# Stacked graph attention layers with ranked neighbour lists and gathered rows

A Trainium2 kernel in Tile, and a series of changes to it. Each change is traced through the code, then its result is given.

The kernel runs a stack of graph attention layers over 26 row tiles of up to 128 nodes, split by `SETS` into sets of 4, 7, 9 and 6 tiles. In `sparse0`, `neighbours` turns adjacency rows into index lists: sync loads pieces, scalar converts them, tensor fills `v` banks in PSUM, vector scans and sorts them, and `note` stores lists whose rows are then ranked by neighbour count. `targets` and `sources` project node rows into the DRAM tiles `table_d` and `own_d`, and GpSimd gathers neighbour rows in parts of up to four, which are scored, weighted and summed in PSUM. Actions are queued by part number with `at_step` and `once_placed`, while Tile orders producers, consumers and slot reuse. `dense0` computes the first layer without lists, and `layers` holds the layers that follow.

## The inputs

The reference program's inputs, by name, type and shape:

~~~text
x: float32 [3327, 256]
adj: int32 [3327, 3327]
L0_gnn_W_src_w: float32 [256, 256]
L0_gnn_W_src_b: float32 [256]
L0_gnn_W_tgt_w: float32 [256, 256]
L0_gnn_W_tgt_b: float32 [256]
L0_gnn_a_w: float32 [256]
L1_gnn_W: float32 [256, 256]
L1_gnn_a: float32 [512]
L2_gnn_W_fc: float32 [256, 256]
L2_gnn_b_fc: float32 [256]
L2_gnn_w_att: float32 [512]
L2_gnn_b_att: float32 []
L3_gnn_t: float32 []
L3_gnn_W1: float32 [4, 256, 64]
L3_gnn_a1: float32 [4, 128]
L3_gnn_W2: float32 [4, 256, 64]
L3_gnn_a2: float32 [4, 128]
~~~

## The kernel

This version passes the check below. Parts that the changes do not touch are left out, as marked.

~~~python
from contextlib import ExitStack
import concourse.bass as bass
import concourse.tile as tile
from concourse import mybir
from concourse.masks import make_identity
from concourse._compat import with_exitstack
F32 = mybir.dt.float32
BF16 = mybir.dt.bfloat16
I32 = mybir.dt.int32
U32 = mybir.dt.uint32
U16 = mybir.dt.uint16
AF = mybir.ActivationFunctionType
ALU = mybir.AluOpType
AX = mybir.AxisListType
PSUM = bass.MemoryType.PSUM
DRAM = bass.MemoryType.DRAM
P = 128
BANK = 512
SLOPE = 0.2
EPS = 1e-5
BIG = 1e30
KMAX = 56
FIRST = 3
BASE = 4096
SETS = (4, 7, 9, 6)
LEVELS = {
    4: (56, 37, 33, 29),
    6: (56, 39, 35, 33, 30, 27),
    7: (56, 39, 36, 34, 32, 29, 27),
    9: (56, 40, 37, 35, 33, 32, 30, 28, 26),
}
FAR = 1e6
ROW = 260
AT_X = 257
AT_TGT = 513
OWN = 773
@with_exitstack
def gat_stack(
    ctx: ExitStack,
    tc: tile.TileContext,
    x: bass.AP,
    x_t: bass.AP,
    adj: bass.AP,
    adj_t: bass.AP,
    w_src_t: bass.AP,
    b_src: bass.AP,
# ... lines 47 to 60 left out
):
# ... lines 62 to 68 left out
    def rows_of(it):
        return min(P, n - it * P)
    ctx.enter_context(nc.allow_non_contiguous_dma(reason="biases as columns, weights by heads"))
    const = ctx.enter_context(tc.tile_pool(name="const", bufs=1))
    nodes = ctx.enter_context(tc.tile_pool(name="nodes", bufs=1))
    small = ctx.enter_context(tc.tile_pool(name="small", bufs=4))
    dram = ctx.enter_context(tc.tile_pool(name="dram", bufs=1, space=DRAM))
    ident = const.tile([P, P], F32, name="ident")
    make_identity(nc, ident)
    minus_half = const.tile([P, 1], F32, name="minus_half")
    nc.vector.memset(minus_half, -0.5)
    h = [nodes.tile([P, dim], F32, name=f"h{it}") for it in range(nt)]
    at_d = dram.tile([nt * P, n], BF16, name="at_d")
    assert n <= BASE
    table_d = dram.tile([n + 1, ROW], F32, name="table_d")
    EARLY = sum(SETS[:-1])
    w1 = const.tile([P, kc, dim + 2], F32, name="w1")
    feats_d = dram.tile([EARLY * P, dim + 2], F32, name="feats_d")
    rate1_d, *rate3_d = [
        [
            dram.tile([nh * (nt // 4 + (b < nt % 4)), P], F32, name=f"rate{x}{b}_d")
# ... lines 90 to 92 left out
    ]
    def copy_rows(engine, dst, src):
        rows = dst.shape[0]
        whole = rows // 16 * 16
        for lo, hi in ((0, whole), (whole, rows)):
            if lo < hi:
                engine.dma_start(dst[lo:hi], src[lo:hi])
    def load_weight(work, src, extra, name):
        t = work.tile([P, kc, dim + extra], F32, tag="weight", name=name)
        nc.sync.dma_start(t[:, :, :dim], src.rearrange("(c p) f -> p c f", p=P))
        return t
    def load_row(work, src, name, tag=None):
        size = src.shape[0]
        if tag is None:
            t = work.tile([P, size], F32, tag="row_" + name, name=name, bufs=1)
        else:
            t = work.tile([P, size], F32, tag=tag, name=name, bufs=4)
        nc.sync.dma_start(
            t, bass.AP(tensor=src.tensor, offset=src.offset, ap=[[0, P], [1, size]])
        )
        return t
    def load_column(const, src, name):
        t = const.tile([P, kc], F32, name=name)
        nc.sync.dma_start(t, src.rearrange("(c p) -> p c", p=P))
        return t
    def dots(work, dst, weight, row, nh):
        for c in range(kc):
            t = work.tile([P, dim], F32, tag="spread", name="dots", bufs=4)
# ... lines 121 to 124 left out
    def attend(it, prob, proj, pool, psum, acc, col, width, copies):
        pn = rows_of(it)
        for g, j0 in enumerate(range(0, nt, 4)):
            js = range(j0, min(j0 + 4, nt))
            ptp = psum.tile([P, 4, P], F32, tag="tp", name="ptp")
            pt = pool.tile([P, 4, P], F32, tag="pt", name="pt", bufs=3)
# ... lines 131 to 155 left out
    def norm(dst, y, pn):
        stats = small.tile([P, nc.vector.BN_STATS_DIM], F32, tag="stats", name="stats")
        nc.vector.bn_stats(stats[:pn], y)
        mv = small.tile([P, nc.vector.BN_AGGR_DIM], F32, tag="mv", name="mv")
        nc.vector.bn_aggr(mv[:pn], stats[:pn])
        rstd = small.tile([P, 1], F32, tag="rstd", name="rstd")
# ... lines 162 to 166 left out
    def residual_norm(work, dst, acc, total, skip, pn):
        inv = small.tile([P, 1], F32, tag="inv", name="inv")
        nc.vector.reciprocal(inv[:pn], total[:pn])
        y = work.tile([P, dim], F32, tag="spread", name="y")
# ... lines 171 to 179 left out
    def cols_of(block):
        return block[0] * P, min(n, (block[-1] + 1) * P)
    def norms(block, ys):
        mv = small.tile([P, len(block), 2], F32, tag="mvs", name="mvs")
        if rows_of(block[-1]) < P:
            nc.vector.memset(mv, 1.0)
        for s, it in enumerate(block):
            pn = rows_of(it)
            stats = small.tile([P, nc.vector.BN_STATS_DIM], F32, tag="stats", name="stats")
# ... lines 189 to 193 left out
    def scaled(block, ys, mv):
        rstd = small.tile([P, len(block)], F32, tag="rstds", name="rstds")
# ... lines 196 to 209 left out
    def sparse0(lost):
        GROUP, TURNS, LEAD, SPREAD = 4, 22, 8, 8
        starts = [sum(SETS[:s]) for s in range(len(SETS))]
        with ExitStack() as s0:
            const0 = s0.enter_context(tc.tile_pool(name="s_const", bufs=1))
            io0 = s0.enter_context(tc.tile_pool(name="s_io", bufs=2))
            gath = s0.enter_context(tc.tile_pool(name="gath", bufs=1))
            ps0 = s0.enter_context(tc.tile_pool(name="s_ps", bufs=2, space=PSUM))
# ... lines 218 to 225 left out
            w_tgt = const0.tile([P, kc, ROW], F32, name="w_tgt0")
            nc.sync.dma_start(w_tgt[:, :, :dim], w_tgt_t.rearrange("(c p) f -> p c f", p=P))
            nc.vector.memset(w_tgt[:, :, dim:], 0.0)
            a_row = load_row(const0, a_w, "a_row")
            bt_row = const0.tile([1, ROW], F32, name="bt_row")
            nc.vector.memset(bt_row, 0.0)
            nc.sync.dma_start(bt_row[:, :dim], b_tgt[None])
            w_src = const0.tile([P, kc, dim + 1], F32, name="w_src0")
            nc.scalar.dma_start(w_src[:, :, :dim], w_src_t.rearrange("(c p) f -> p c f", p=P))
            nc.vector.memset(w_src[:, :, dim:], 0.0)
            bs_row = const0.tile([1, dim + 1], F32, name="bs_row")
            nc.vector.memset(bs_row[:, dim:], BIG)
            nc.sync.dma_start(bs_row[:, :dim], b_src[None])
            for c in range(kc):
                t = io0.tile([P, dim], F32, tag="minus", name="dots0")
# ... lines 241 to 245 left out
            ones = const0.tile([P, P], F32, name="ones")
            nc.vector.memset(ones, 1.0)
            a_ps = ps0.tile([P, BANK], F32, tag="a", name="a_ps", bufs=1)
            nc.scalar.mul(a_ps[:, :dim], a_row, 1.0 - SLOPE)
            nc.scalar.copy(a_ps[:, dim : dim + 1], ones[:, :1])
            raised = const0.tile([P, P], BF16, name="raised")
            nc.vector.tensor_scalar_mul(raised, ident, float(BASE))
            minus_one = const0.tile([P, P], BF16, name="minus_one")
            nc.vector.tensor_scalar_mul(minus_one, ident, -1.0)
            PIECE = 2 * BANK
            pieces = [(lo, min(n, lo + PIECE)) for lo in range(0, n, PIECE)]
            code = const0.tile([65, BANK], BF16, name="code")
            nc.vector.memset(code, 0.0)
            nc.vector.memset(code[64:65, :], 1.0)
            for row, pattern in ((0, [[16, BANK // 16], [0, 16]]), (32, [[0, BANK // 16], [1, 16]])):
                digit = io0.tile([P, PIECE], I32, tag="adj_i", name="digit", bufs=3)
                nc.gpsimd.iota(digit[:33, :BANK], pattern=pattern, base=0, channel_multiplier=0)
                nc.vector.tensor_copy(code[row : row + 1, :], digit[row : row + 1, :BANK])
            leads = const0.tile([65, len(banks_n), P], BF16, name="leads")
# ... lines 265 to 267 left out
            upto = const0.tile([P, P], F32, name="upto")
            digit = io0.tile([P, PIECE], I32, tag="adj_i", name="digit", bufs=3)
            nc.gpsimd.iota(digit[:, :P], pattern=[[1, P]], base=0, channel_multiplier=0)
            nc.vector.tensor_copy(upto, digit[:, :P])
            own_i = const0.tile([P, nt], U32, name="own_i")
# ... lines 273 to 277 left out
            marks = const0.tile([P, nt, 2], F32, name="own_marks")
            nc.vector.tensor_copy(marks[:, :, 0], own_i)
            minus_own = const0.tile([P, nt], F32, name="minus_own")
            nc.vector.tensor_scalar_mul(minus_own, own_i, -1.0)
            diag_i = const0.tile([P, nt], I32, name="diag_i")
            nc.vector.memset(diag_i, 0)
            for lo, hi in ((0, n // P), (n // P, nt)):
                if lo < hi:
                    nc.scalar.dma_start(
                        diag_i[: min(P, n - lo * P), lo:hi],
                        bass.AP(
                            tensor=adj.tensor, offset=adj.offset + lo * P * (n + 1),
                            ap=[[n + 1, min(P, n - lo * P)], [P * (n + 1), hi - lo]],
                        ),
                    )
            nc.vector.tensor_copy(marks[:, :, 1], diag_i)
            counts = const0.tile([P, nt, len(pieces) + 2], F32, name="counts")
            nc.vector.memset(counts, 0.0)
            nc.vector.tensor_scalar(
                counts[:, :, len(pieces)], marks[:, :, 1], -1.0, -float(KMAX),
                op0=ALU.mult, op1=ALU.add,
            )
            x_t_p = x_t.rearrange("(c p) n -> p c n", p=P)
            own_d = []
            for s, size in enumerate(SETS):
                lo, hi = starts[s] * P, min(n, (starts[s] + size) * P)
                own_d.append(dram.tile([size * P, OWN], F32, name=f"own{s}_d"))
                if s == 0:
                    copy_rows(nc.gpsimd, own_d[s][: hi - lo, AT_X : AT_X + dim], x[lo:hi, :])
            def own_rows(it):
                s = max(s for s in range(len(SETS)) if starts[s] <= it)
                at0 = (it - starts[s]) * P
                return own_d[s][at0 : at0 + P, :]
            def columns_of(it):
                pn = rows_of(it)
                xt = io0.tile([P, kc, P], F32, tag="xt", name="xt", bufs=4)
                nc.sync.dma_start(xt[:, :, :pn], x_t_p[:, :, it * P : it * P + pn])
                return xt, pn
            def project(p, xt, pn, weight, bias=None):
                for k in range(kc):
                    nc.tensor.matmul(
                        p[:pn, : weight.shape[2]], xt[:, k, :pn], weight[:, k, :],
                        start=(k == 0), stop=(k == kc - 1 and bias is None),
                    )
                if bias is not None:
                    nc.tensor.matmul(
                        p[:pn, : weight.shape[2]], ones[:1, :pn], bias, start=False, stop=True
                    )
            def targets(it):
                xt, pn = columns_of(it)
                row = io0.tile([P, ROW], F32, tag="row", name="row", bufs=3)
                if pn < P:
                    nc.vector.memset(row, 0.0)
                pt = ps0.tile([P, BANK], F32, tag="acc", name="pt")
                project(pt, xt, pn, w_tgt, bt_row)
                yield
                nc.scalar.copy(row[:pn], pt[:pn, :ROW])
                nc.scalar.dma_start(table_d[1 + it * P : 1 + it * P + pn, :], row[:pn])
                nc.scalar.dma_start(own_rows(it)[:, AT_TGT:], row)
                yield
            def sources(it):
                xt, pn = columns_of(it)
                yield
                pss = ps0.tile([P, BANK], F32, tag="v", name="pss", bufs=3)
                project(pss, xt, pn, w_src, bs_row)
                yield
                minus = io0.tile([P, dim + 1], F32, tag="minus", name="minus")
                if pn < P:
                    nc.vector.memset(minus, 0.0)
                    nc.scalar.dma_start(own_rows(it)[pn:, AT_X : AT_X + dim], minus[pn:, :dim])
                nc.scalar.mul(minus[:pn], pss[:pn, : dim + 1], -1.0)
                nc.scalar.dma_start(own_rows(it)[:, : dim + 1], minus)
                yield
            lists_d = [
                dram.tile([size * P, KMAX + 2], U32, name=f"lists{s}_d")
                for s, size in enumerate(SETS)
            ]
            sums_d = [
                dram.tile([size * P, dim], F32, name=f"sums{s}_d") for s, size in enumerate(SETS)
# ... lines 357 to 373 left out
            def steps_of(s):
                return SETS[s] * (len(banks_n) + 2) + 8
            def neighbours(s):
                size = SETS[s]
                keys = io0.tile([P, max(SETS)], F32, tag="keys", name="keys")
                ranks = io0.tile([P, max(SETS)], F32, tag="ranks", name="ranks")
                ranks_i = io0.tile([P, max(SETS)], U32, tag="ranks_i", name="ranks_i")
                key_rows = io0.tile([P, max(SETS) * P], F32, tag="key_rows", name="key_rows", bufs=1)
# ... lines 382 to 385 left out
                def load(t, p):
                    lo, hi = pieces[p]
                    it, pn = starts[s] + t, rows_of(starts[s] + t)
                    adj_i = loaded[t, p] = io0.tile(
                        [P, PIECE], I32, tag="adj_i", name="adj_i", bufs=3
                    )
                    copy_rows(
                        nc.sync, adj_i[:pn, : hi - lo], adj[it * P : it * P + pn, lo:hi]
                    )
                def convert(t, p):
                    lo, hi = pieces[p]
                    it, pn = starts[s] + t, rows_of(starts[s] + t)
                    adj_b = cast[t, p] = io0.tile(
                        [P, PIECE], BF16, tag="adj_b", name="adj_b", bufs=3
                    )
                    if pn < P:
                        nc.vector.memset(adj_b, 0.0)
                    nc.scalar.activation(
                        adj_b[:pn, : hi - lo], loaded.pop((t, p))[:pn, : hi - lo], AF.Copy,
                        accum_out=counts[:pn, it, p : p + 1],
                    )
                def fill(t, b):
# ... lines 408 to 410 left out
                    v = filled[t, b] = ps0.tile([P, BANK], F32, tag="v", name="v", bufs=3)
# ... lines 412 to 423 left out
                def scan(t, b):
                    if b == 0:
                        cands[t] = io0.tile([P, 8 + 8 * len_c], F32, tag="cand", name="cand")
                    spread = cands[t][:, 8:].rearrange("p (f c) -> p c f", f=8)
                    v, w = filled.pop((t, b)), banks_n[b][1] - banks_n[b][0]
                    c0 = sum(map(len, chunks[:b]))
                    for c, view in enumerate(chunks[b]):
                        nc.vector.max(spread[:, c0 + c, :], view(v[:, :w]))
                def sort(t):
                    cand = cands.pop(t)
                    few = cand[:, : 8 + FIRST * len_c]
                    nc.vector.max(cand[:, :8], cand[:, 8 + FIRST * len_c :])
                    found = founds[t] = io0.tile([P, KMAX], F32, tag="found", name="found")
                    for r in range(0, KMAX, 8):
                        nc.vector.max(found[:, r : r + 8], few)
                        if r + 8 < KMAX:
                            nc.vector.match_replace(
                                out=few, in_to_replace=found[:, r : r + 8], in_values=few,
                                imm_value=0.0,
                            )
                def note(t):
                    it, found = starts[s] + t, founds.pop(t)
                    payload = io0.tile(
                        [P, KMAX + 2], U32 if s else F32, tag=f"pay{t}", name="payload", bufs=1
                    )
                    nc.vector.tensor_scalar(
                        payload[:, :KMAX], found, 1.0 - BASE, 0.0, op0=ALU.add, op1=ALU.max
                    )
                    nc.scalar.copy(payload[:, KMAX:], marks[:, it, :])
                    payloads.append(payload)
                    junk = io0.tile([P, KMAX], F32, tag="junk_f", name="junk")
                    missing = counts[:, it, len(pieces) + 1 :]
                    nc.vector.tensor_scalar(
                        junk, found, BASE - 0.5, 0.0, op0=ALU.is_lt, op1=ALU.add,
                        accum_out=missing,
                    )
                def key(t):
                    it = starts[s] + t
                    nc.scalar.activation(
                        keys[:, t : t + 1], counts[:, it, len(pieces) + 1 :], AF.Identity,
                        bias=minus_own[:, it : it + 1], scale=-4096.0,
                    )
                    key_diag = io0.tile([P, P], F32, tag="key_diag", name="key_diag")
                    nc.scalar.activation(key_diag, ident, AF.Copy, scale=keys[:, t : t + 1])
                    return key_diag
                def spread_key(t, key_diag):
                    row = ps0.tile([P, BANK], F32, tag="v", name="key_row", bufs=3)
                    nc.tensor.matmul(row[:, :P], ones, key_diag, start=True, stop=True)
                    return row
                def keep_key(t, row):
                    nc.scalar.copy(key_rows[:, t * P : (t + 1) * P], row[:, :P])
                turning = {}
                def turn_key(t, stage):
                    if t < 0 or t >= size:
                        return
                    if stage == 0:
                        turning[t] = key(t)
                    elif stage == 1:
                        turning[t] = spread_key(t, turning[t])
                    else:
                        keep_key(t, turning.pop(t))
                for k in all_pieces[:3]:
                    load(*k)
                convert(*all_pieces[0])
                for g in range(-2, len(units)):
                    if g + 2 < len(units):
                        t, b = units[g + 2]
                        if b % 2 == 0:
                            at = all_pieces.index((t, b // 2))
                            if at + 1 < len(all_pieces):
                                convert(*all_pieces[at + 1])
# ... lines 495 to 497 left out
                    if g >= 0:
                        t, b = units[g]
                        scan(t, b)
                        if b == 0:
                            of_rows[t] = sources(starts[s] + t)
                            next(of_rows[t])
                        if b in (3, 5):
                            next(of_rows[t])
                        if b in (1, 2, 4):
                            turn_key(t - 1, (1, 2, 4).index(b))
# ... lines 508 to 512 left out
                    yield
                for stage in range(3):
                    yield
                    turn_key(size - 1, stage)
                yield
                yield
                for t in range(size):
                    junk = io0.tile([P, max(SETS) * P], U16, tag="junk_r", name="junk2", bufs=1)
# ... lines 521 to 529 left out
            def permute(size, ranks, ranks_i, payloads):
                at = io0.tile([P, 2, max(SETS)], F32, tag="places", name="places", bufs=1)
# ... lines 532 to 541 left out
                sorted_ps = ps0.tile([P, BANK], F32, tag="v", name="sorted", bufs=3)
                for t in range(size):
                    unit = io0.tile([P, P], F32, tag="key_diag", name="unit")
# ... lines 545 to 547 left out
                    pick = io0.tile([P, max(SETS)], F32, tag="keys", name="pick")
# ... lines 549 to 551 left out
                    moving = io0.tile(
# ... lines 553 to 562 left out
                lst = io0.tile([P, max(SETS), KMAX + 2], U32, tag="lst", name="lst")
                nc.vector.tensor_copy(
                    lst[:, :size, :].rearrange("p t k -> p (t k)"), sorted_ps[:, :cols]
                )
                listed[0] = lst
            def write_list(s, t):
                ranks_i, payloads = placed[s]
                nc.gpsimd.indirect_dma_start(
                    out=lists_d[s][:, :],
                    out_offset=bass.IndirectOffsetOnAxis(ap=ranks_i[:, t : t + 1], axis=0),
                    in_=payloads[t][:, :], in_offset=None,
                )
            def read_lists(s):
                lst = io0.tile([P, max(SETS), KMAX + 2], U32, tag="lst", name="lst")
                nc.gpsimd.dma_start(
                    lst[:, : SETS[s], :], lists_d[s].rearrange("(t p) k -> p t k", p=P)
                )
                listed[s] = lst
            pens = {}
            def judge(s):
                pen = pens[s] = io0.tile([P, max(SETS)], F32, tag="pen", name="pen")
                nc.vector.tensor_scalar(
                    pen[:, : SETS[s]], listed[s][:, : SETS[s], KMAX + 1], 0.0, -FAR,
                    op0=ALU.is_equal, op1=ALU.mult,
                )
            tiles = [(s, t) for s, size in enumerate(SETS) for t in range(size)]
            places = {key: LEVELS[SETS[key[0]]][key[1]] for key in tiles}
            def cuts_of(kt):
                ends = list(range(0, kt, GROUP)) + [kt]
                if kt % GROUP == 1:
                    ends[-2] -= 1
                return list(zip(ends, ends[1:]))
            parts = [(key, k0, k1) for key in tiles for k0, k1 in cuts_of(places[key])]
            SHIFT = (12 - len(parts)) % TURNS
            held = {}
            between = []
            def gather_own(s, t):
                entry = held[s, t] = {"g": {}}
                lst = entry["lst"] = listed[s][:, t, :]
                own = entry["own"] = io0.tile([P, OWN], F32, tag="own", name="own_of", bufs=4)
                nc.gpsimd.indirect_dma_start(
                    out=own[:, :], out_offset=None, in_=own_d[s][:, :],
                    in_offset=bass.IndirectOffsetOnAxis(ap=lst[:, KMAX : KMAX + 1], axis=0),
                )
            def gather(q):
# ... lines 608 to 611 left out
                g = gath.tile([P, GROUP, ROW], F32, tag=f"g{(q + SHIFT) % TURNS}", name="g")
# ... lines 613 to 622 left out
            def lay_out(s, t):
                entry, kt = held[s, t], places[s, t]
                minus = entry["minus"] = ps0.tile([P, BANK], F32, tag="minus", name="minus_ps")
# ... lines 626 to 629 left out
            def largest(y, rows, minus_src, m):
                nc.vector.tensor_tensor(
                    y, rows, minus_src[:, None, :].to_broadcast([P, m, dim + 1]), op=ALU.max
                )
            def weighted(y, sc):
                nc.vector.scalar_tensor_tensor(
                    y, y, 1.0, a_ps[:, : dim + 1], op0=ALU.mult, op1=ALU.mult, accum_out=sc
                )
            def score(q):
# ... lines 639 to 641 left out
                if k0 == 0:
                    entry["sc"] = io0.tile([P, KMAX + 1], F32, tag="sc", name="sc", bufs=3)
                    y_own = io0.tile([P, 1, dim + 1], F32, tag="y_own", name="y_own", bufs=1)
                    largest(y_own, own[:, None, AT_TGT : AT_TGT + dim + 1], minus_src, 1)
                sc = entry["sc"]
                y = io0.tile([P, GROUP, dim + 1], F32, tag="y0", name="y0")
# ... lines 648 to 656 left out
            def weights(s, t):
                entry = held[s, t]
                kt, sc = places[s, t], entry["sc"]
                top = io0.tile([P, 1], F32, tag="top", name="top")
# ... lines 661 to 663 left out
                total = entry["total"] = io0.tile([P, 1], F32, tag="total", name="total", bufs=3)
                w = entry["w"] = io0.tile([P, KMAX + 1], F32, tag="w0", name="w0", bufs=3)
# ... lines 666 to 668 left out
            def combine(s, t, i):
# ... lines 670 to 673 left out
                def scale(rows, k):
                    nc.scalar.activation(rows, rows, AF.Copy, scale=w[:, k : k + 1])
                def add_up(dst, rows, start=False, stop=False):
                    nc.tensor.matmul(dst, ident, rows, start=start, stop=stop)
                if i == 0:
                    entry["acc"] = ps0.tile([P, 2, dim], F32, tag="acc", name="acc0")
# ... lines 680 to 694 left out
            def add_input(s, t):
                entry = held[s, t]
                inv = io0.tile([P, 1], F32, tag="inv0", name="inv0")
                nc.vector.reciprocal(inv, entry["total"])
                y = entry["y"] = io0.tile([P, dim], F32, tag="hs", name="hs")
# ... lines 700 to 715 left out
            def take(s):
                for t in range(SETS[s]):
                    it = starts[s] + t
                    pn = rows_of(it)
                    copy_rows(nc.scalar, h[it][:pn], sums_d[s][t * P : t * P + pn, :])
            moments = {}
            def finish_sums(s):
                for _ in settle(s):
                    pass
            def settle(s):
                block = range(starts[s], starts[s] + SETS[s])
                mv = small.tile([P, max(SETS), 2], F32, tag="mv0", name="mv0", bufs=2)
                if rows_of(block[-1]) < P:
                    nc.vector.memset(mv, 1.0)
                for k, it in enumerate(block):
                    pn = rows_of(it)
                    stats = small.tile([P, nc.vector.BN_STATS_DIM], F32, tag="stats", name="stats")
# ... lines 733 to 736 left out
                rstd = small.tile([P, max(SETS)], F32, tag="rstd0", name="rstd0", bufs=2)
# ... lines 738 to 740 left out
            def finish_root(s):
                rstd = moments[s][1][:, : SETS[s]]
                nc.gpsimd.tensor_tensor(
                    rstd, rstd, minus_half.to_broadcast([P, SETS[s]]), op=ALU.pow
                )
# ... lines 746 to 754 left out
            columns1 = const0.tile([P, EARLY], F32, name="columns1")
            rows1 = []
            turned1 = {}
            def load_next():
                nc.sync.dma_start(w1[:, :, :dim], l1_w_t.rearrange("(c p) f -> p c f", p=P))
                for v in (l1_a[dim:], l1_a[:dim]):
                    t = io0.tile([P, dim], F32, tag="minus", name="row1")
# ... lines 762 to 765 left out
            def early_bank():
                return ps0.tile([P, BANK], F32, tag="v", name="early", bufs=3)
            def dots_next(x):
                for c in range(kc):
                    t = io0.tile([P, dim], F32, tag="hs", name="dots1")
# ... lines 771 to 774 left out
            def turn_next(it):
# ... lines 776 to 780 left out
                ht = turned1[it] = io0.tile([P, kc, P], F32, tag="xt", name="ht1", bufs=4)
                nc.scalar.copy(ht, bank[:, : kc * P].rearrange("p (k i) -> p k i", k=kc))
            def project_next(it):
                ht, p = turned1.pop(it), early_bank()[:, : dim + 2]
                project(p, ht, P, w1)
                f = io0.tile([P, ROW], F32, tag="row", name="feat1", bufs=3)
# ... lines 787 to 795 left out
                for b, block in enumerate(blocks):
                    if it == block[-1]:
# ... lines 798 to 802 left out
                        row = io0.tile([P, P], F32, tag="key_diag", name="rate_rows1")
                        nc.scalar.copy(row[:t], m[:t])
                        nc.sync.dma_start(rate1_d[b][:, :], row[:t])
            none = io0.tile([1, ROW], F32, tag="row", name="none", bufs=3)
            nc.vector.memset(none, 0.0)
            nc.vector.memset(none[:, dim : dim + 1], -FAR)
            nc.scalar.dma_start(table_d[0:1, :], none)
            first = neighbours(0)
            for it in range(nt):
                for _ in targets(it):
                    pass
                next(first, None)
                next(first, None)
            for _ in first:
                pass
# ... lines 818 to 823 left out
            due = {}
            def at_step(q, what, *args):
                due.setdefault(q, []).append(lambda: what(*args))
            def once_placed(q, what, *args):
                due_gathers.setdefault(q, []).append(lambda: what(*args))
            due_gathers = {}
            for q, (key, k0, _) in enumerate(parts):
                if k0 == 0:
                    if key[1] == 0:
                        at_step(q, judge, key[0])
                        at_step(q, lay_out, *key)
                    else:
                        once_placed(q - 3, gather_own, *key)
                        at_step(q - 2, lay_out, *key)
            for q, key in ends.items():
                count = len(cuts_of(places[key]))
                for i in range(count):
                    at_step(q + 1 + i * SPREAD // max(count, SPREAD), combine, *key, i)
                at_step(q + 10, add_input, *key)
                at_step(q + 13, between.append, lambda key=key: put_back(*key))
                if key[1] == SETS[key[0]] - 1 and key[0] < len(SETS) - 1:
# ... lines 845 to 859 left out
            for s in range(1, len(SETS)):
                lo, hi = starts[s] * P, min(n, (starts[s] + SETS[s]) * P)
                copy_rows(nc.sync, own_d[s][: hi - lo, AT_X : AT_X + dim], x[lo:hi, :])
            ahead, owed, steps = [], {}, 0
            for s in range(1, len(SETS)):
                at = begins[s] - LEAD - 2
                at_step(at, read_lists, s)
                at -= SETS[s] // 2 + 1
                for it in range(SETS[s]):
                    at_step(at, between.append, lambda s=s, it=it: write_list(s, it))
                ahead.append(neighbours(s))
                steps += steps_of(s)
                owed[at] = steps
# ... lines 873 to 910 left out
    def dense0():
        with ExitStack() as l0:
            work = l0.enter_context(tc.tile_pool(name="work0", bufs=2))
            proj0 = l0.enter_context(tc.tile_pool(name="proj0", bufs=1))
            proj = proj0.tile([P, nt, dim], F32, name="proj")
            const0 = l0.enter_context(tc.tile_pool(name="const0", bufs=1))
            big0 = l0.enter_context(tc.tile_pool(name="big0", bufs=1))
            io0 = l0.enter_context(tc.tile_pool(name="io0", bufs=2))
            relus = l0.enter_context(tc.tile_pool(name="relus", bufs=8))
            ps_sc = l0.enter_context(tc.tile_pool(name="ps_sc", bufs=2, space=PSUM))
            ps0 = l0.enter_context(tc.tile_pool(name="ps0", bufs=1, space=PSUM))
# ... lines 922 to 927 left out
            G = 32
            window = const0.tile([P, kc, 2 * G - 1], F32, name="window")
            nc.vector.memset(window, 0.0)
            nc.vector.tensor_copy(window[:, :, G - 1], a_col)
            qa = const0.tile([P, kc], F32, name="qa")
            nc.vector.tensor_scalar_mul(qa, a_col, SLOPE / (1.0 - SLOPE))
            qa_wide = const0.tile([P, kc, BANK], F32, name="qa_wide")
            nc.vector.tensor_copy(qa_wide, qa[:, :, None].to_broadcast([P, kc, BANK]))
            tgt_t = big0.tile([P, kc, n], F32, name="tgt_t")
            x_t_p = x_t.rearrange("(c p) n -> p c n", p=P)
            for j0 in range(0, n, BANK):
                jw = min(BANK, n - j0)
                xt = relus.tile([P, kc, BANK], F32, tag="relu", name="xt")
                nc.sync.dma_start(xt[:, :, :jw], x_t_p[:, :, j0 : j0 + jw])
                for c in range(kc):
                    pg = ps_sc.tile([P, BANK], F32, tag="sc", name="pg")
# ... lines 944 to 954 left out
                for i0 in range(0, jw, P):
                    iw = min(P, jw - i0)
                    pg = ps_sc.tile([P, BANK], F32, tag="sc", name="pr")
# ... lines 958 to 973 left out
            def finish0(it, z):
                pn = rows_of(it)
                xr = io0.tile([P, dim], F32, tag="xr", name="xr")
                copy_rows(nc.sync, xr[:pn], x[it * P : it * P + pn, :])
                top = small.tile([P, 1], F32, tag="top", name="top")
                nc.vector.tensor_reduce(top[:pn], z[:pn], axis=AX.X, op=ALU.max, negate=True)
                total = small.tile([P, 1], F32, tag="total", name="total")
                nc.scalar.activation(z[:pn], z[:pn], AF.Exp, bias=top[:pn], accum_out=total[:pn])
                yield
                acc = ps0.tile([P, dim], F32, tag="acc", name="acc0")
# ... lines 984 to 987 left out
            for it in range(nt):
                pn = rows_of(it)
                xt = io0.tile([P, kc, P], F32, tag="xti", name="xti")
                nc.sync.dma_start(xt[:, :, :pn], x_t_p[:, :, it * P : it * P + pn])
                src = io0.tile([P, kc, P], F32, tag="src", name="src")
                if pn < P:
                    nc.vector.memset(src, 0.0)
                for c in range(kc):
                    pg = ps0.tile([P, BANK], F32, tag="tp", name="pgs")
# ... lines 997 to 1007 left out
                z = io0.tile([P, n], F32, tag="z0", name="z0")
                for lo, hi in zip(cuts, cuts[1:]):
                    width = hi - lo
                    adj_i = io0.tile([P, widest], I32, tag="adj", name="adj_i")
                    copy_rows(nc.sync, adj_i[:pn, :width], adj[it * P : it * P + pn, lo:hi])
                    mask = io0.tile([P, widest], BF16, tag="mask", name="mask")
# ... lines 1014 to 1017 left out
                    sc = ps_sc.tile([P, width_sc], F32, tag="sc", name="sc")
# ... lines 1019 to 1030 left out
                    for q in range(G):
                        groups = [g for g in range(P // G) if g * G + q < pn]
                        for c in range(kc):
                            rs = []
                            for g in groups:
                                i = g * G + q
                                r = relus.tile([P, widest], F32, tag="relu", name="relu")
# ... lines 1038 to 1069 left out
    def layers(rs, early=0, rest=None):
        work = rs.enter_context(tc.tile_pool(name="work", bufs=2))
        feats = rs.enter_context(tc.tile_pool(name="feats", bufs=1))
        rates = rs.enter_context(tc.tile_pool(name="rates", bufs=1))
        edges = rs.enter_context(tc.tile_pool(name="edges", bufs=3))
        turn_p = rs.enter_context(tc.tile_pool(name="turn_p", bufs=1))
        ps = rs.enter_context(tc.tile_pool(name="ps", bufs=1, space=PSUM))
        spare = [0]
        def bank(i):
            return ps.tile([P, BANK], F32, tag=f"b{i}", name=f"acc{i}")
        def misc(banks):
            spare[0] += 1
            i = banks[spare[0] % len(banks)]
            return ps.tile([P, BANK], F32, tag=f"b{i}", name="misc")
        class Layer:
            def __init__(self, name, slot, nh, leaky, load, bias=None, rate_d=None):
# ... lines 1086 to 1090 left out
                else:
                    self.weight = work.tile(
# ... lines 1093 to 1100 left out
            def project(self, j, ht, banks):
                pn = rows_of(j)
                nh, width = self.nh, dim // self.nh
                pacc = misc(banks)
                for k in range(kc):
                    nc.tensor.matmul(
                        pacc[:pn, : dim + self.extra], ht[:, k, :pn], self.weight[:, k, :],
                        start=(k == 0), stop=(k == kc - 1),
                    )
                last = pacc[:pn, dim : dim + nh]
                if self.leaky:
                    f = feats.tile([P, dim + 2 * heads], F32, tag=f"{self.slot}{j}", name="feat")
                    nc.scalar.activation(f[:pn, dim : dim + nh], last, AF.Exp)
                    nc.scalar.activation(
                        f[:pn, dim + nh : dim + 2 * nh], last, AF.Exp, scale=SLOPE - 1.0
                    )
                    for lo in range(0, dim, width):
                        nc.scalar.activation(
                            f[:pn, lo : lo + width], pacc[:pn, lo : lo + width], AF.Copy,
                            scale=f[:pn, dim + lo // width : dim + lo // width + 1],
                        )
                    b = [j in block for block in blocks].index(True)
                    size, at0 = len(blocks[b]), j - blocks[b][0]
                    if at0 == 0:
                        self.columns = small.tile(
                            [P, heads * max(sizes)], F32, tag="columns", name="columns", bufs=2
                        )
                        if rows_of(blocks[b][-1]) < P:
                            nc.vector.memset(self.columns, 0.0)
                    nc.scalar.activation(
                        self.columns[:, : nh * size].rearrange("p (h s) -> p h s", h=nh)[
                            :pn, :, at0
                        ],
                        pacc[:pn, dim + nh : dim + 2 * nh], AF.Exp, scale=1.0 - SLOPE,
                    )
                else:
                    f = feats.tile([P, 3, dim + 2], BF16, tag=f"{self.slot}{j}", name="feat3")
                    v = work.tile([P, dim + 1], F32, tag="v", name="v")
                    nc.vector.tensor_add(v[:pn, :dim], pacc[:pn, :dim], self.bias[:pn])
                    nc.scalar.activation(v[:pn, dim : dim + 1], last, AF.Exp)
                    nc.vector.tensor_scalar_mul(v[:pn, :dim], v[:pn, :dim], v[:pn, dim : dim + 1])
                    for s in range(3):
                        nc.scalar.copy(f[:pn, s, : dim + 1], v[:pn])
                        if s < 2:
                            nc.vector.tensor_sub(v[:pn], v[:pn], f[:pn, s, : dim + 1])
                self.feat[j] = f
            def send_rates(self, b, banks):
                m, t = misc(banks), self.nh * len(blocks[b])
                nc.tensor.matmul(m[:t, :P], self.columns[:, :t], ident, start=True, stop=True)
                row = work.tile([P, P], F32, tag="spread", name="rate_rows", bufs=4)
                nc.scalar.copy(row[:t], m[:t, :P])
                nc.gpsimd.dma_start(self.rate_d[b][:, :], row[:t])
            def load_rates(self, b):
                rate = rates.tile(
# ... lines 1155 to 1162 left out
            def weigh(self, j, b, at, h_of):
# ... lines 1164 to 1166 left out
                e = edges.tile([P, wide], F32, tag="e", name="e", bufs=8)
# ... lines 1168 to 1172 left out
        def adjacent(j, b, first=False):
# ... lines 1174 to 1176 left out
            at = edges.tile([P, wide], BF16, tag="at", name="at")
# ... lines 1178 to 1180 left out
            at_i = edges.tile([P, wide], I32, tag="e", name="at_i", bufs=8)
# ... lines 1182 to 1185 left out
        def turn(it, banks):
            pn = rows_of(it)
            ht = turn_p.tile([P, kc, P], F32, tag="turned", name="turned", bufs=2)
# ... lines 1189 to 1211 left out
        LATER = 4
# ... lines 1213 to 1219 left out
        def work_until(done):
            while not done():
                assert pending
                work_off()
        def one_head(layer, nxt, banks_next):
            for b, block in enumerate(blocks):
# ... lines 1226 to 1254 left out
                for s, it in enumerate(block):
                    pn = rows_of(it)
                    inv = small.tile([P, 1], F32, tag="inv", name="inv")
# ... lines 1258 to 1265 left out
        def many_heads(layer, nxt, finish):
            pairs = layer.nh // 2
            for b, block in enumerate(blocks):
# ... lines 1269 to 1299 left out
                o = turn_p.tile([P, pairs, wide], F32, tag="ht", name="o")
                sums = edges.tile([P, wide], F32, tag="e", name="sums", bufs=8)
# ... lines 1302 to 1306 left out
                pending.append(finish(b, o, sums))
        def staged(units, stages):
            last = max(at for _, at in units) + max(lag for lag, _ in stages)
            for step in range(last + 1):
# ... lines 1311 to 1331 left out
        def below(dst, v):
            nc.scalar.activation(dst, v, AF.Relu, scale=-1.0)
            nc.scalar.activation(dst, dst, AF.Exp, scale=-1.0)
        def finish_hidden(b, o, sums):
            block = blocks[b]
            inv = small.tile([P, max(sizes) * heads], F32, tag="invs", name="invs", bufs=2)
            yield from inverses(block, sums, inv)
            held = {}
            def cols(u):
                return u[0] * P, min((u[-1] + 1) * P, cols_of(block)[1] - cols_of(block)[0])
            def spread(u):
# ... lines 1343 to 1356 left out
                t = held[u[0]] = work.tile(
# ... lines 1358 to 1360 left out
            def scale(u):
                lo, hi = cols(u)
                v, t = o[:, :, lo:hi], held[u[0]][:, :, : hi - lo]
                nc.vector.tensor_tensor(v, v, t, op=ALU.mult)
                below(t, v)
            def elu(u):
                lo, hi = cols(u)
                v, t = o[:, :, lo:hi], held.pop(u[0])[:, :, : hi - lo]
                nc.vector.scalar_tensor_tensor(v, t, -1.0, v, op0=ALU.add, op1=ALU.max)
            def project(u):
                for s in u:
                    l3b.project(block[s], o[:, :, s * P : (s + 1) * P], (6, 7))
# ... lines 1373 to 1381 left out
        def finish_last(b, o, sums):
            block = blocks[b]
            inv = small.tile([P, max(sizes) * heads], F32, tag="invs", name="invs", bufs=2)
            yield from inverses(block, sums, inv)
            mv = small.tile([P, len(block), 2], F32, tag="mvs", name="mvs")
# ... lines 1387 to 1389 left out
            def back(s):
# ... lines 1391 to 1397 left out
                both = work.tile([P, 2, 2 * P], F32, tag="spread", name="both", bufs=4)
# ... lines 1399 to 1413 left out
            def add(s):
# ... lines 1415 to 1421 left out
                stats = small.tile([P, nc.vector.BN_STATS_DIM], F32, tag="stats", name="stats")
# ... lines 1423 to 1430 left out
        heads_at = turn_p.tile([P, heads], F32, name="heads_at")
# ... lines 1432 to 1434 left out
        def load_plain(w, row_src, row_dst):
            def load(t):
                nc.sync.dma_start(t[:, :, :dim], w.rearrange("(c p) f -> p c f", p=P))
                return load_row(work, row_src, "src", "spread"), load_row(work, row_dst, "dst", "spread")
            return load
        def load_heads(w, a):
            def load(t):
                for k in range(kc):
                    nc.sync.dma_start(
                        t[:, k, :dim].rearrange("p (h d) -> p h d", h=heads),
                        w[:, k * P : (k + 1) * P, :].rearrange("h p d -> p h d"),
                    )
                rows = []
                for s, name in enumerate(("src", "dst")):
                    r = work.tile([P, dim], F32, tag="spread", name=name, bufs=4)
                    nc.sync.dma_start(
                        r.rearrange("p (h d) -> p h d", h=heads),
                        bass.AP(
                            tensor=a.tensor, offset=a.offset + s * hd,
                            ap=[[0, P], [2 * hd, heads], [1, hd]],
                        ),
                    )
                    rows.append(r)
                return rows
# ... lines 1459 to 1479 left out
        def fetch(js):
            for j in js:
                if j < early:
                    f = feats.tile([P, dim + 2 * heads], F32, tag=f"f{j}", name="feat")
# ... lines 1484 to 1514 left out
    lost = nodes.tile([P, 2 * nt], F32, name="lost")
# ... lines 1516 to 1519 left out
    with ExitStack() as fs:
        ps_f = fs.enter_context(tc.tile_pool(name="ps_f", bufs=1, space=PSUM))
        most = small.tile([P, 2], F32, tag="most", name="most")
# ... lines 1523 to 1525 left out
        marks = ps_f.tile([1, 1], F32, name="marks")
        nc.tensor.matmul(marks, most[:, 0:1], most[:, 1:2], start=True, stop=True)
        marks_i = small.tile([1, 1], I32, tag="marks", name="marks_i")
# ... lines 1529 to 1534 left out
def build(arrays):
    import concourse.bacc as bacc
    nc = bacc.Bacc("TRN2", target_bir_lowering=False, num_devices=1)
    args = [
        nc.dram_tensor(name, a.shape, mybir.dt.from_np(a.dtype), kind="ExternalInput").ap()
        for name, a in arrays.items()
    ]
    args.append(
        nc.dram_tensor("out_0_dram", arrays["in_x_dram"].shape, F32, kind="ExternalOutput").ap()
# ... lines 1544 to 1547 left out
def laid_out(inputs):
    import numpy as np
    def put(name, turn=lambda a: a):
        return np.ascontiguousarray(turn(np.asarray(inputs[name])))
    def turned(a):
        return a.T
# ... lines 1554 to 1574 left out
def kernel(**inputs):
    from concourse.bass_utils import run_bass_kernel_spmd
    arrays = laid_out(inputs)
    nc = build(arrays)
    r = run_bass_kernel_spmd(nc, [arrays], core_ids=[0])
    return r.results[0]["out_0_dram"]
~~~

## The check

Each version is built for the chip and then run in the instruction-level simulator with its race detector on. The run must end, and the outputs must be finite and agree with the reference within bounds. A version can fail by a data race (a PSUM bank conflict among them), a semaphore race, a deadlock, NaN or inf, wrong values, a read of memory that it has not written, or a refusal by the build. The simulator fills memory that was never written with NaN and refuses most reads of bytes that still belong to an earlier tile. Tile gives a tile its slot at its first write; tiles of one tag take their slots in the order in which the code first writes them, while other ready work may be reordered; a deadlock over slots is found when the kernel is built.

## Change 1, to the kernel above

~~~diff
--- before.py
+++ after.py
@@ -227,9 +227,12 @@
             nc.sync.dma_start(w_tgt[:, :, :dim], w_tgt_t.rearrange("(c p) f -> p c f", p=P))
             nc.vector.memset(w_tgt[:, :, dim:], 0.0)
             a_row = load_row(const0, a_w, "a_row")
-            bt_row = const0.tile([1, ROW], F32, name="bt_row")
-            nc.vector.memset(bt_row, 0.0)
-            nc.sync.dma_start(bt_row[:, :dim], b_tgt[None])
+            bt_rows = const0.tile([P, ROW], F32, name="bt_rows")
+            nc.vector.memset(bt_rows[:, dim:], 0.0)
+            nc.sync.dma_start(
+                bt_rows[:, :dim],
+                bass.AP(tensor=b_tgt.tensor, offset=b_tgt.offset, ap=[[0, P], [1, dim]]),
+            )
             w_src = const0.tile([P, kc, dim + 1], F32, name="w_src0")
             nc.scalar.dma_start(w_src[:, :, :dim], w_src_t.rearrange("(c p) f -> p c f", p=P))
             nc.vector.memset(w_src[:, :, dim:], 0.0)
@@ -290,13 +293,14 @@
                             ap=[[n + 1, min(P, n - lo * P)], [P * (n + 1), hi - lo]],
                         ),
                     )
-            nc.vector.tensor_copy(marks[:, :, 1], diag_i)
             counts = const0.tile([P, nt, len(pieces) + 2], F32, name="counts")
             nc.vector.memset(counts, 0.0)
-            nc.vector.tensor_scalar(
-                counts[:, :, len(pieces)], marks[:, :, 1], -1.0, -float(KMAX),
-                op0=ALU.mult, op1=ALU.add,
-            )
+            def mark_own():
+                nc.vector.tensor_copy(marks[:, :, 1], diag_i)
+                nc.vector.tensor_scalar(
+                    counts[:, :, len(pieces)], marks[:, :, 1], -1.0, -float(KMAX),
+                    op0=ALU.mult, op1=ALU.add,
+                )
             x_t_p = x_t.rearrange("(c p) n -> p c n", p=P)
             own_d = []
             for s, size in enumerate(SETS):
@@ -329,11 +333,14 @@
                 if pn < P:
                     nc.vector.memset(row, 0.0)
                 pt = ps0.tile([P, BANK], F32, tag="acc", name="pt")
-                project(pt, xt, pn, w_tgt, bt_row)
-                yield
-                nc.scalar.copy(row[:pn], pt[:pn, :ROW])
+                project(pt, xt, pn, w_tgt)
+                yield
+                nc.vector.tensor_add(row[:pn], pt[:pn, :ROW], bt_rows[:pn])
                 nc.scalar.dma_start(table_d[1 + it * P : 1 + it * P + pn, :], row[:pn])
-                nc.scalar.dma_start(own_rows(it)[:, AT_TGT:], row)
+                if it < SETS[0]:
+                    nc.scalar.dma_start(own_rows(it)[:, AT_TGT:], row)
+                elif pn < P:
+                    nc.scalar.dma_start(own_rows(it)[pn:, AT_TGT:], row[pn:])
                 yield
             def sources(it):
                 xt, pn = columns_of(it)
@@ -486,6 +493,14 @@
                     load(*k)
                 convert(*all_pieces[0])
                 for g in range(-2, len(units)):
+                    if g >= 0:
+                        t, b = units[g]
+                        if b in (1, 2, 3):
+                            turn_key(t - 1, b - 1)
+                        if b == 0:
+                            of_rows[t] = sources(starts[s] + t)
+                        if b in (0, 4, 5):
+                            next(of_rows[t])
                     if g + 2 < len(units):
                         t, b = units[g + 2]
                         if b % 2 == 0:
@@ -498,13 +513,6 @@
                     if g >= 0:
                         t, b = units[g]
                         scan(t, b)
-                        if b == 0:
-                            of_rows[t] = sources(starts[s] + t)
-                            next(of_rows[t])
-                        if b in (3, 5):
-                            next(of_rows[t])
-                        if b in (1, 2, 4):
-                            turn_key(t - 1, (1, 2, 4).index(b))
                         if b == len(banks_n) - 1:
                             yield
                             sort(t)
@@ -809,6 +817,8 @@
             nc.scalar.dma_start(table_d[0:1, :], none)
             first = neighbours(0)
             for it in range(nt):
+                if it == 3:
+                    mark_own()
                 for _ in targets(it):
                     pass
                 next(first, None)
@@ -860,6 +870,7 @@
             for s in range(1, len(SETS)):
                 lo, hi = starts[s] * P, min(n, (starts[s] + SETS[s]) * P)
                 copy_rows(nc.sync, own_d[s][: hi - lo, AT_X : AT_X + dim], x[lo:hi, :])
+                copy_rows(nc.sync, own_d[s][: hi - lo, AT_TGT:], table_d[1 + lo : 1 + hi, :])
             ahead, owed, steps = [], {}, 0
             for s in range(1, len(SETS)):
                 at = begins[s] - LEAD - 2
~~~

The change adds the target bias from `bt_rows` on the vector engine, defers the diagonal marks into `mark_own`, moves `sources` and `turn_key` ahead of the bank work, and copies later sets' target columns from `table_d`. Two things are to be checked: whether the three `v` slots can always be released in the new first-write order, and whether every `own_d` target column is written before `gather_own` reads it.

On entering a step, `v` for banks b and b + 1 is filled and unscanned: two of three slots. At b = 2 `key_row` takes the third, and the fill of bank 4 waits for `scan(t, 2)`. At b = 3 `keep_key` frees `key_row` before the fill of bank 5. At b = 4 `pss` takes the third, and the fill of bank 6 waits for `scan(t, 4)`. At b = 5 `nc.scalar.mul` frees `pss` before the next fill. Each waiting fill and the scan that frees its slot stand in one step, and the vector add in `targets` comes between steps. It needs only matmuls earlier in the code, so no scan that those matmuls wait for stands behind it. Between steps no more slots are held than in the kernel above, so the `early` banks find no less room.

For set 0, `if it < SETS[0]:` stores all 260 target columns. For sets 1 to 3, `copy_rows` moves `table_d[1 + lo : 1 + hi, :]` into `AT_TGT:`, 773 - 513 = 260 columns; padding rows come from the zeroed `row[pn:]`. Tile orders these DMAs by their DRAM tiles, ahead of `gather_own`.

`mark_own()` precedes `targets(3)`, while `note(0)` falls in the first step of `it` = 5, so `marks` is complete when copied.

Verdict: it passes the check.

Result: the version passed the check.

## Change 2, to the kernel above

~~~diff
--- before.py
+++ after.py
@@ -444,7 +444,7 @@
                 def note(t):
                     it, found = starts[s] + t, founds.pop(t)
                     payload = io0.tile(
-                        [P, KMAX + 2], U32 if s else F32, tag=f"pay{t}", name="payload", bufs=1
+                        [P, KMAX + 2], F32, tag=f"pay{t}" if s == 0 else "pay", name="payload", bufs=1 if s == 0 else 3
                     )
                     nc.vector.tensor_scalar(
                         payload[:, :KMAX], found, 1.0 - BASE, 0.0, op0=ALU.add, op1=ALU.max
~~~

The change makes every `payload` an F32 tile and, for sets after the first, replaces the per-tile tags with one tag `pay` of three slots. Two things are to be checked: whether each `pay` slot can be released before a later `note` needs it, and whether the indirect DMA in `write_list` delivers F32 `payload` values correctly into the U32 `lists_d`.

`SETS[1]` is 7, so `note` writes seven payloads for set 1, all of tag `pay` with three slots. Each is read by `in_=payloads[t][:, :]` in `write_list`, which also needs `ranks_i` from `placed[1]`. The rank loop stands after `turn_key(size - 1, stage)`, when `key_rows` holds the keys of all seven tiles.

Tiles 0, 1 and 2 fill the three slots. In `note(3)` the ready write `nc.scalar.copy(payload[:, KMAX:], marks[:, it, :])` asks for a fourth. Behind it on the scalar engine, which `tc.manual_schedule` keeps in the order written, stand the activations of `key(3)`. So tile 3's key is not made, set 1 has no ranks, `write_list(1, 0)` cannot read payload 0, and no slot comes free for the copy. The circle is closed.

The scatter's dtype change is not what breaks: it is issued from `nc.gpsimd`, where the Trainium skill (DMA) places casts, and the indices are whole numbers of at most 4096. The schedule stops before any scatter of set 1.

Verdict: it deadlocks.

Result: the version deadlocked.

~~~text
DeadlockException: Deadlock detected!
Tile g_1904 (needed by I-1907, InstDMACopy from kernel.py::614) is waiting for a slot of tag 'g9' of pool 'gath' (bufs=1); all of that tag's slots are held by g_963.
Tile payload_1747 (needed by I-1749, InstTensorCopy from kernel.py::452) is waiting for a slot of tag 'pay' of pool 's_io' (bufs=3); all of that tag's slots are held by payload_1252, payload_1420, payload_1584.
Tile adj_i_1803 (needed by I-1804, InstDMACopy from kernel.py::99) is waiting for a slot of tag 'adj_i' (without tag= or offset=, a tile's tag is its name) of pool 's_io' (bufs=3); all of that tag's slots are held by adj_i_1681, adj_i_1694, adj_i_1754.
[cut]
~~~

## Change 3, to the kernel above

~~~diff
--- before.py
+++ after.py
@@ -24,10 +24,10 @@
 BASE = 4096
 SETS = (4, 7, 9, 6)
 LEVELS = {
-    4: (56, 37, 33, 29),
-    6: (56, 39, 35, 33, 30, 27),
-    7: (56, 39, 36, 34, 32, 29, 27),
-    9: (56, 40, 37, 35, 33, 32, 30, 28, 26),
+    4: (56, 38, 34, 30),
+    6: (56, 39, 36, 33, 31, 28),
+    7: (56, 40, 37, 35, 32, 30, 28),
+    9: (56, 40, 37, 35, 33, 32, 30, 29, 27),
 }
 FAR = 1e6
 ROW = 260
~~~

The change raises half of the neighbour counts in `LEVELS` by one, which also alters `parts` and `SHIFT`. Two things are to be checked: whether each `g` slot's earlier part has been combined before `gather` needs that slot again, and whether the steps set by `begins` still let `write_list` and `read_lists` finish before a set's first `gather`.

With `GROUP` = 4, `cuts_of` gives 14 parts to 56 places and at most 10 to every other level. Only 36 to 37 and 28 to 29 add a part, so `parts` grows from 245 to 247 and `SHIFT` goes from 9 to 7. `SHIFT` rotates all 22 tags alike: part q still shares its tag next with part q + 22. A tile of 14 parts combines part 0 fourteen steps after that part's index, and `i * SPREAD // max(count, SPREAD)` never grows faster than i, so no distance is larger. 22 - 14 leaves 8, which is `LEAD`.

Set 0 keeps 14 + 10 + 9 + 8 = 41 parts, so set 1 starts where it did. Set 2 starts at 107 instead of 106, set 3 at 190 instead of 188. The offsets `LEAD + 2` and `SETS[s] // 2 + 1` are fixed, and `owed[at]` uses the same `at` as the writes, so no set has fewer parts for its lists.

An added place without a neighbour holds 0 through `op1=ALU.max` and selects `table_d` row 0, whose column `dim` is `-FAR`.

Verdict: it passes the check.

Result: the version passed the check.

## Change 4, on top of change 3

~~~diff
--- before.py
+++ after.py
@@ -31,9 +31,9 @@
 }
 FAR = 1e6
 ROW = 260
-AT_X = 257
-AT_TGT = 513
-OWN = 773
+AT_X = 260
+AT_TGT = 516
+OWN = 776
 @with_exitstack
 def gat_stack(
     ctx: ExitStack,
~~~

The change moves `AT_X` to 260, `AT_TGT` to 516 and `OWN` to 776, so that the input and target fields of an `own_d` row start at multiples of four elements. Two things are to be checked: whether every use of `own` and `own_d` takes its field from these constants, and whether every column that `gather_own` reads from `own_d` has been written.

The DRAM tile is `[size * P, OWN]` and `own` is `[P, OWN]`. Inputs go to `AT_X : AT_X + dim`, targets to `AT_TGT:`, and `score` reads `AT_TGT : AT_TGT + dim + 1`. The negated source field is `: dim + 1` and starts at 0 in any layout. These uses follow the constants, and 776 - 516 = 260 still matches `row`.

The writers of an `own_d` row now cover these columns: `minus` writes 0 to 256, the copy of `x` writes 260 to 515, and `row` writes 516 to 775. Columns 257, 258 and 259 have no writer, since `dim + 1` is 257 and `AT_X` is 260. Yet `gather_own` moves `in_=own_d[s][:, :]` into `own[:, :]`, whole rows of 776.

The first such gather, on `own_d[0]`, therefore carries three unwritten columns in each of its 128 rows. The simulator fills them with NaN, and the DMA moves NaN. The gap belongs to no field, so on a chip it would only be copied along; it is the simulator's rule that is broken.

Verdict: it produces NaN or inf.

Result: the version produced NaN or inf.

~~~text
NonfiniteError: own0_d_200 has 384 nan elements, 0.3865979381443299% of the runs that the gather moves
~~~

## Change 5, to the kernel above

~~~diff
--- before.py
+++ after.py
@@ -227,9 +227,12 @@
             nc.sync.dma_start(w_tgt[:, :, :dim], w_tgt_t.rearrange("(c p) f -> p c f", p=P))
             nc.vector.memset(w_tgt[:, :, dim:], 0.0)
             a_row = load_row(const0, a_w, "a_row")
-            bt_row = const0.tile([1, ROW], F32, name="bt_row")
-            nc.vector.memset(bt_row, 0.0)
-            nc.sync.dma_start(bt_row[:, :dim], b_tgt[None])
+            bt_rows = const0.tile([P, ROW], F32, name="bt_rows")
+            nc.vector.memset(bt_rows[:, dim:], 0.0)
+            nc.sync.dma_start(
+                bt_rows[:, :dim],
+                bass.AP(tensor=b_tgt.tensor, offset=b_tgt.offset, ap=[[0, P], [1, dim]]),
+            )
             w_src = const0.tile([P, kc, dim + 1], F32, name="w_src0")
             nc.scalar.dma_start(w_src[:, :, :dim], w_src_t.rearrange("(c p) f -> p c f", p=P))
             nc.vector.memset(w_src[:, :, dim:], 0.0)
@@ -329,11 +332,14 @@
                 if pn < P:
                     nc.vector.memset(row, 0.0)
                 pt = ps0.tile([P, BANK], F32, tag="acc", name="pt")
-                project(pt, xt, pn, w_tgt, bt_row)
-                yield
-                nc.scalar.copy(row[:pn], pt[:pn, :ROW])
+                project(pt, xt, pn, w_tgt)
+                yield
+                nc.vector.tensor_add(row[:pn], pt[:pn, :ROW], bt_rows[:pn])
                 nc.scalar.dma_start(table_d[1 + it * P : 1 + it * P + pn, :], row[:pn])
-                nc.scalar.dma_start(own_rows(it)[:, AT_TGT:], row)
+                if it < SETS[0]:
+                    nc.scalar.dma_start(own_rows(it)[:, AT_TGT:], row)
+                elif pn < P:
+                    nc.scalar.dma_start(own_rows(it)[pn:, AT_TGT:], row[pn:])
                 yield
             def sources(it):
                 xt, pn = columns_of(it)
~~~

The change adds the target bias from `bt_rows` on the vector engine instead of by a matmul, and limits the target-column stores into `own_d` to the first set and the padding rows. Two things are to be checked: whether `bt_rows` holds the bias or zero in every column added to `row`, and whether all target columns that `gather_own` reads from `own_d` are written.

`bt_rows[:, dim:]` is set to 0.0 and `bt_rows[:, :dim]` receives `b_tgt` on all 128 partitions, so all 260 added columns are defined.

Target columns: `if it < SETS[0]:` stores set 0, and `elif pn < P:` stores padding rows only. Real rows of sets 1 to 3 get no target columns, yet `gather_own` reads them: a fault when the kernel runs. The build stops sooner.

Two lead steps and nine each for tiles 0 and 1 put tile 2's b = 2 and b = 3 in `it` = 11. At b = 3 the three `v` slots hold bank 4, `key_row` and bank 5, and the matmul into `pss` waits. `targets(12)` comes next, before b = 4. Its matmuls stand behind `pss` on the tensor engine; its `tensor_add` waits for them on vector, ahead of `scan(2, 4)` and `scan(2, 5)`; its `table_d` store waits for `row` on scalar, ahead of `keep_key`. In `sparse0`, `tc.manual_schedule` keeps the tensor, vector and scalar engines in the order written. All three releases wait for `pss`, and `pss` waits for one of them.

Verdict: it deadlocks.

Result: the version deadlocked.

~~~text
DeadlockException: Deadlock detected!
Tile xt_691 (needed by I-692, InstDMACopy from kernel.py::317) is waiting for a slot of tag 'xt' (without tag= or offset=, a tile's tag is its name) of pool 's_io' (bufs=4); all of that tag's slots are held by xt_554, xt_601, xt_638, xt_667.
Tile adj_i_624 (needed by I-625, InstDMACopy from kernel.py::99) is waiting for a slot of tag 'adj_i' (without tag= or offset=, a tile's tag is its name) of pool 's_io' (bufs=3); all of that tag's slots are held by adj_i_543, adj_i_577, adj_i_611.
Tile pss_597 (needed by I-598, InstMatmult from kernel.py::321) is waiting for a slot of tag 'v' of pool 's_ps' (bufs=3); all of that tag's slots are held by key_row_587, v_579, v_589.
If the tiles on a line above must be live at the same time, raise bufs= for their tag or give some of them another tag.
[cut]
~~~

## Change 6, to the kernel above

This one passes the check and is taken as given; later changes start from it.

~~~diff
--- before.py
+++ after.py
@@ -34,6 +34,7 @@
 AT_X = 257
 AT_TGT = 513
 OWN = 773
+AT_LIST = OWN
 @with_exitstack
 def gat_stack(
     ctx: ExitStack,
@@ -301,7 +302,7 @@
             own_d = []
             for s, size in enumerate(SETS):
                 lo, hi = starts[s] * P, min(n, (starts[s] + size) * P)
-                own_d.append(dram.tile([size * P, OWN], F32, name=f"own{s}_d"))
+                own_d.append(dram.tile([size * P, OWN if s == 0 else AT_LIST + KMAX + 2], F32, name=f"own{s}_d"))
                 if s == 0:
                     copy_rows(nc.gpsimd, own_d[s][: hi - lo, AT_X : AT_X + dim], x[lo:hi, :])
             def own_rows(it):
@@ -333,7 +334,7 @@
                 yield
                 nc.scalar.copy(row[:pn], pt[:pn, :ROW])
                 nc.scalar.dma_start(table_d[1 + it * P : 1 + it * P + pn, :], row[:pn])
-                nc.scalar.dma_start(own_rows(it)[:, AT_TGT:], row)
+                nc.scalar.dma_start(own_rows(it)[:, AT_TGT:OWN], row)
                 yield
             def sources(it):
                 xt, pn = columns_of(it)
@@ -349,7 +350,7 @@
                 nc.scalar.dma_start(own_rows(it)[:, : dim + 1], minus)
                 yield
             lists_d = [
-                dram.tile([size * P, KMAX + 2], U32, name=f"lists{s}_d")
+                dram.tile([size * P, AT_LIST + KMAX + 2], F32, name=f"lists{s}_d")
                 for s, size in enumerate(SETS)
             ]
             sums_d = [
@@ -444,7 +445,7 @@
                 def note(t):
                     it, found = starts[s] + t, founds.pop(t)
                     payload = io0.tile(
-                        [P, KMAX + 2], U32 if s else F32, tag=f"pay{t}", name="payload", bufs=1
+                        [P, KMAX + 2], F32, tag=f"pay{t}" if s == 0 else "pay", name="payload", bufs=1 if s == 0 else 3
                     )
                     nc.vector.tensor_scalar(
                         payload[:, :KMAX], found, 1.0 - BASE, 0.0, op0=ALU.add, op1=ALU.max
@@ -457,6 +458,8 @@
                         junk, found, BASE - 0.5, 0.0, op0=ALU.is_lt, op1=ALU.add,
                         accum_out=missing,
                     )
+                    if s:
+                        nc.scalar.dma_start(own_d[s][t * P : (t + 1) * P, AT_LIST:], payload)
                 def key(t):
                     it = starts[s] + t
                     nc.scalar.activation(
@@ -565,19 +568,32 @@
                     lst[:, :size, :].rearrange("p t k -> p (t k)"), sorted_ps[:, :cols]
                 )
                 listed[0] = lst
+            staged = {}
             def write_list(s, t):
-                ranks_i, payloads = placed[s]
-                nc.gpsimd.indirect_dma_start(
-                    out=lists_d[s][:, :],
-                    out_offset=bass.IndirectOffsetOnAxis(ap=ranks_i[:, t : t + 1], axis=0),
-                    in_=payloads[t][:, :], in_offset=None,
-                )
+                if t < SETS[s]:
+                    stage = staged[s, t] = io0.tile([P, AT_LIST + KMAX + 2], F32, tag="stage", name="stage")
+                    nc.sync.dma_start(stage, own_d[s][t * P : (t + 1) * P, :])
+                if t:
+                    ranks_i, _ = placed[s]
+                    nc.gpsimd.indirect_dma_start(
+                        out=lists_d[s][:, :],
+                        out_offset=bass.IndirectOffsetOnAxis(ap=ranks_i[:, t - 1 : t], axis=0),
+                        in_=staged.pop((s, t - 1))[:, :], in_offset=None,
+                    )
             def read_lists(s):
+                while between:
+                    between.pop(0)()
+                read = io0.tile([P, AT_LIST + KMAX + 2], F32, tag="stage", name="read")
+                read = read[:, : max(SETS) * (KMAX + 2)].rearrange("p (t k) -> p t k", k=KMAX + 2)
+                nc.sync.dma_start(
+                    read[:, : SETS[s], :],
+                    lists_d[s].rearrange("(t p) k -> p t k", p=P)[:, :, AT_LIST:],
+                )
                 lst = io0.tile([P, max(SETS), KMAX + 2], U32, tag="lst", name="lst")
-                nc.gpsimd.dma_start(
-                    lst[:, : SETS[s], :], lists_d[s].rearrange("(t p) k -> p t k", p=P)
-                )
                 listed[s] = lst
+                return read
+            def keep_lists(s, read):
+                nc.scalar.copy(listed[s][:, : SETS[s], :], read[:, : SETS[s], :])
             pens = {}
             def judge(s):
                 pen = pens[s] = io0.tile([P, max(SETS)], F32, tag="pen", name="pen")
@@ -599,7 +615,10 @@
             def gather_own(s, t):
                 entry = held[s, t] = {"g": {}}
                 lst = entry["lst"] = listed[s][:, t, :]
-                own = entry["own"] = io0.tile([P, OWN], F32, tag="own", name="own_of", bufs=4)
+                own = entry["own"] = io0.tile([P, OWN], F32, tag="own", name="own_of", bufs=3)
+                if s:
+                    nc.sync.dma_start(own, lists_d[s][t * P : (t + 1) * P, :OWN])
+                    return
                 nc.gpsimd.indirect_dma_start(
                     out=own[:, :], out_offset=None, in_=own_d[s][:, :],
                     in_offset=bass.IndirectOffsetOnAxis(ap=lst[:, KMAX : KMAX + 1], axis=0),
@@ -831,9 +850,11 @@
                 if k0 == 0:
                     if key[1] == 0:
                         at_step(q, judge, key[0])
-                        at_step(q, lay_out, *key)
+                        if key[0]:
+                            once_placed(q - 2, gather_own, *key)
+                        at_step(q - 2 if key[0] else q, lay_out, *key)
                     else:
-                        once_placed(q - 3, gather_own, *key)
+                        once_placed(q - 2, gather_own, *key)
                         at_step(q - 2, lay_out, *key)
             for q, key in ends.items():
                 count = len(cuts_of(places[key]))
@@ -863,9 +884,12 @@
             ahead, owed, steps = [], {}, 0
             for s in range(1, len(SETS)):
                 at = begins[s] - LEAD - 2
-                at_step(at, read_lists, s)
+                reads = {}
+                at_step(at - 1, lambda s, reads: reads.update({s: read_lists(s)}), s, reads)
+                at_step(at, lambda s, reads: keep_lists(s, reads[s]), s, reads)
+                at -= 2
                 at -= SETS[s] // 2 + 1
-                for it in range(SETS[s]):
+                for it in range(SETS[s] + 1):
                     at_step(at, between.append, lambda s=s, it=it: write_list(s, it))
                 ahead.append(neighbours(s))
                 steps += steps_of(s)
~~~

## Change 7, on top of change 6

~~~diff
--- before.py
+++ after.py
@@ -887,7 +887,7 @@
                 reads = {}
                 at_step(at - 1, lambda s, reads: reads.update({s: read_lists(s)}), s, reads)
                 at_step(at, lambda s, reads: keep_lists(s, reads[s]), s, reads)
-                at -= 2
+                at -= 1
                 at -= SETS[s] // 2 + 1
                 for it in range(SETS[s] + 1):
                     at_step(at, between.append, lambda s=s, it=it: write_list(s, it))
~~~

The change queues the `write_list` calls of each later set one step later, and moves that set's `owed` entry with them. Two things are to be checked: whether `placed` holds the set's ranks when its first scatter is issued, and whether every `write_list` call has run, with its `stage` slots releasable, before `read_lists` writes `read` and reads `lists_d`.

The appends of `write_list` and `owed[at] = steps` use one `at`. For set 1, `SETS[s] // 2 + 1` is 4, so both move from `begins[s]` - 16 to `begins[s]` - 15. `steps` sums `steps_of` up to this set, 7 * 9 + 8 = 71 for set 1, so the whole generator, with its rank loop at the tail, is due at the part where the writes are queued. The call with t = 0 only loads `stage`; `placed[s]` is first read in the call with t = 1. The ranks are there for the first scatter.

`read_lists` stays at `begins[s]` - 11, four parts later. Its `while between:` loop issues whatever is still queued, front first, so for set 1 all eight calls stand before the read. Call t writes `stage` t into the slot freed by the scatter of t - 2, made in the call before; the last call loads nothing and scatters the last tile. `read` then takes a slot whose scatter is already issued and does not depend on `read`. Its DMA reads `lists_d[s]`, so Tile makes it wait for every scatter into that tile.

Verdict: it passes the check.

Result: the version passed the check.
